# SAGE layers 1 and 2: leaky ReLU taken from the dense product in PSUM, with a four-slot half-bank ring and a scaled bias

A Trainium2 kernel in raw Bass, reviewed for correctness before it was run.

## The reference

~~~python
import numpy as np
import jax
import jax.numpy as jnp
def _softmax(x, axis=-1):
    return jax.nn.softmax(x, axis=axis)
def _gelu(x):
    return jax.nn.gelu(x, approximate=True)
def _silu(x):
    return jax.nn.silu(x)
def _sigmoid(x):
    return jax.nn.sigmoid(x)
def _layernorm(x, axis=-1, eps=1e-05):
    m = jnp.mean(x, axis=axis, keepdims=True)
    v = jnp.var(x, axis=axis, keepdims=True)
    return (x - m) / jnp.sqrt(v + eps)
def _scatter_add(tgt, idx, src, axis=0):
    return tgt.at[idx].add(src)
def _segment_sum(src, seg, n):
    return jax.ops.segment_sum(src, seg, n)
kernel_name = 'mk_gnn_preln_d2_gnn_r32_9a9099'
def setup_inputs(seed: int=0):
    np.random.seed(seed)
    _w = jnp.asarray
    def _rec_inputs():
        import jax
        import jax.numpy as jnp
        _gk = jax.random.key(seed)
        x = -0.0003713 + 1 * jax.random.normal(jax.random.fold_in(_gk, 1), (50000, 128), jnp.float32)
        _s = jax.random.randint(jax.random.fold_in(_gk, 2), (25000,), 0, 50000, jnp.int32)
        _d = jax.random.randint(jax.random.fold_in(_gk, 3), (25000,), 0, 50000, jnp.int32)
        _loop = jnp.arange(50000, dtype=jnp.int32)
        src = jnp.concatenate([_s, _d, _loop])
        dst = jnp.concatenate([_d, _s, _loop])
        _o = jnp.argsort(dst, stable=True)
        src = src[_o]
        dst = dst[_o]
        edge_attr_64 = -5.16925e-05 + 1.00005 * jax.random.normal(jax.random.fold_in(_gk, 11), (1650000, 64), jnp.float32)
        return (x, src, dst, edge_attr_64)
    x, src, dst, edge_attr_64 = _rec_inputs()
    def _L0_gnn_setup():
        import jax, jax.numpy as jnp
        import numpy as np
        N_NODES = 3125
        N_EDGES = 50000
        IN_CH = 128
        HID_CH = 128
        NEG_SLOPE = 0.01
        key = jax.random.key(seed)
        ks = jax.random.split(key, 8)
        scale_in = 1.0 / np.sqrt(IN_CH)
        scale_h = 1.0 / np.sqrt(HID_CH)
        return {'x': jax.random.normal(ks[0], (N_NODES, IN_CH), dtype=jnp.float32), 'edge_index': jax.random.randint(ks[1], (2, N_EDGES), 0, N_NODES, dtype=jnp.int64), 'Wl1': jax.random.normal(ks[2], (HID_CH, IN_CH), dtype=jnp.float32) * scale_in, 'bl1': jnp.zeros((HID_CH,), dtype=jnp.float32), 'Wr1': jax.random.normal(ks[3], (HID_CH, IN_CH), dtype=jnp.float32) * scale_in, 'Wlh': jax.random.normal(ks[4], (2, HID_CH, HID_CH), dtype=jnp.float32) * scale_h, 'blh': jnp.zeros((2, HID_CH), dtype=jnp.float32), 'Wrh': jax.random.normal(ks[5], (2, HID_CH, HID_CH), dtype=jnp.float32) * scale_h}
    _L0_gnn_all = _L0_gnn_setup()
    _L0_gnn_in = {k: v for k, v in _L0_gnn_all.items() if k in ('Wl1', 'bl1', 'Wr1', 'Wlh', 'blh', 'Wrh')}
    del _L0_gnn_all
    def _L1_gnn_setup():
        import jax, jax.numpy as jnp
        import numpy as np
        NEG_SLOPE = 0.2
        key = jax.random.key(seed)
        ks = jax.random.split(key, 10)
        N, E, D, ED = (3125, 50000, 128, 64)
        x = jax.random.normal(ks[0], (N, D), dtype=jnp.float32)
        edge_index = jax.random.randint(ks[1], (2, E), 0, N, dtype=jnp.int32)
        edge_attr = jax.random.normal(ks[2], (E, ED), dtype=jnp.float32)
        s = 1.0 / np.sqrt(D)
        W = jax.random.normal(ks[3], (D, D), dtype=jnp.float32) * s
        att_src = jax.random.normal(ks[4], (D,), dtype=jnp.float32) * s
        att_dst = jax.random.normal(ks[5], (D,), dtype=jnp.float32) * s
        bias = jnp.zeros((D,), dtype=jnp.float32)
        We = jax.random.normal(ks[6], (ED, D), dtype=jnp.float32) / np.sqrt(ED)
        be = jnp.zeros((D,), dtype=jnp.float32)
        return {'x': x, 'edge_index': edge_index, 'edge_attr': edge_attr, 'W': W, 'att_src': att_src, 'att_dst': att_dst, 'bias': bias, 'We': We, 'be': be}
    _L1_gnn_all = _L1_gnn_setup()
    _L1_gnn_in = {k: v for k, v in _L1_gnn_all.items() if k in ('W', 'att_src', 'att_dst', 'bias', 'We', 'be')}
    del _L1_gnn_all
    return {'x': x, 'src': src, 'dst': dst, 'edge_attr_64': edge_attr_64, 'L0_gnn_Wl1': _L0_gnn_in['Wl1'], 'L0_gnn_bl1': _L0_gnn_in['bl1'], 'L0_gnn_Wr1': _L0_gnn_in['Wr1'], 'L0_gnn_Wlh': _L0_gnn_in['Wlh'], 'L0_gnn_blh': _L0_gnn_in['blh'], 'L0_gnn_Wrh': _L0_gnn_in['Wrh'], 'L1_gnn_W': _L1_gnn_in['W'], 'L1_gnn_att_src': _L1_gnn_in['att_src'], 'L1_gnn_att_dst': _L1_gnn_in['att_dst'], 'L1_gnn_bias': _L1_gnn_in['bias'], 'L1_gnn_We': _L1_gnn_in['We'], 'L1_gnn_be': _L1_gnn_in['be']}
def reference(x, src, dst, edge_attr_64, L0_gnn_Wl1, L0_gnn_bl1, L0_gnn_Wr1, L0_gnn_Wlh, L0_gnn_blh, L0_gnn_Wrh, L1_gnn_W, L1_gnn_att_src, L1_gnn_att_dst, L1_gnn_bias, L1_gnn_We, L1_gnn_be):
    import jax
    import jax.numpy as jnp
    def _L0_gnn_ref(x, edge_index, Wl1, bl1, Wr1, Wlh, blh, Wrh):
        import jax, jax.numpy as jnp
        import numpy as np
        N_NODES = 3125
        N_EDGES = 50000
        IN_CH = 128
        HID_CH = 128
        NEG_SLOPE = 0.01
        N = x.shape[0]
        src = edge_index[0]
        dst = edge_index[1]
        deg = jax.ops.segment_sum(jnp.ones_like(dst, dtype=x.dtype), dst, num_segments=N)
        inv_deg = (1.0 / jnp.maximum(deg, 1.0))[:, None]
        def sage_conv(h, Wl, b, Wr):
            agg = jax.ops.segment_sum(h[src], dst, num_segments=N) * inv_deg
            return agg @ Wl.T + b + h @ Wr.T
        h = jax.nn.leaky_relu(sage_conv(x, Wl1, bl1, Wr1), NEG_SLOPE)
        for i in range(Wlh.shape[0]):
            h = jax.nn.leaky_relu(sage_conv(h, Wlh[i], blh[i], Wrh[i]), NEG_SLOPE)
        return h
    def _L1_gnn_ref(x, edge_index, edge_attr, W, att_src, att_dst, bias, We, be):
        import jax, jax.numpy as jnp
        import numpy as np
        NEG_SLOPE = 0.2
        N = x.shape[0]
        edge_feat = edge_attr @ We + be
        h = x @ W
        loop = jnp.arange(N, dtype=edge_index.dtype)
        src = jnp.concatenate([edge_index[0], loop])
        dst = jnp.concatenate([edge_index[1], loop])
        a_s = h @ att_src
        a_d = h @ att_dst
        e = jax.nn.leaky_relu(a_s[src] + a_d[dst], NEG_SLOPE)
        seg_max = jax.ops.segment_max(e, dst, num_segments=N)
        e = jnp.exp(e - seg_max[dst])
        denom = jax.ops.segment_sum(e, dst, num_segments=N)
        alpha = e / (denom[dst] + 1e-16)
        out = jax.ops.segment_sum(h[src] * alpha[:, None], dst, num_segments=N)
        return out + bias
    edge_index = jnp.stack([src, dst])
    h = jnp.maximum(_layernorm(x, axis=-1), 0.0)
    x = x + _L0_gnn_ref(h, edge_index, L0_gnn_Wl1, L0_gnn_bl1, L0_gnn_Wr1, L0_gnn_Wlh, L0_gnn_blh, L0_gnn_Wrh)
    h = jnp.maximum(_layernorm(x, axis=-1), 0.0)
    x = x + _L1_gnn_ref(h, edge_index, edge_attr_64, L1_gnn_W, L1_gnn_att_src, L1_gnn_att_dst, L1_gnn_bias, L1_gnn_We, L1_gnn_be)
    return x
_drawn_inputs = setup_inputs
def setup_inputs(seed=0):
    import zlib
    import numpy as np
    out = dict(_drawn_inputs(seed))
    spreads = {'L0_gnn_bl1': (0.0, 0.1),
     'L0_gnn_blh': (0.0, 0.1),
     'L1_gnn_bias': (0.0, 0.1),
     'L1_gnn_be': (0.0, 0.1)}
    factors = {'L1_gnn_att_dst': 3.175}
    for name, (base, spread) in spreads.items():
        noise = np.random.default_rng([zlib.crc32(name.encode()), seed]).standard_normal(out[name].shape)
        drawn = base * np.exp(spread * noise) if base else spread * noise
        out[name] = jnp.asarray(drawn.astype(out[name].dtype))
    for name, factor in factors.items():
        out[name] = (out[name] * factor).astype(out[name].dtype)
    return out
~~~

## The kernel before

This version passed the check below.

Parts that the change does not touch are left out, as marked.

~~~python
import concourse.bass as bass
from concourse import mybir
from contextlib import ExitStack
F32 = mybir.dt.float32
BF16 = mybir.dt.bfloat16
I32 = mybir.dt.int32
ALU = mybir.AluOpType
ACT = mybir.ActivationFunctionType
AX = mybir.AxisListType
P = 128
N = 50000
E = 100000
D = 128
TILE = 2 * P
NG = -(-N // TILE)
NPAD = NG * TILE
TAIL = N - (NG - 1) * TILE
BEYOND = 1 << 20
NW = 3
SG = 4
NSG = NG // SG
SW = 2 * SG + 1
WG = 16
GW = 2 * WG + 1
GROUPS = -(-NG // WG)
LAST_W = 2 * (NG - (GROUPS - 1) * WG) + 1
NWIN = (GROUPS - 1) * GW + LAST_W
GROUP_ROWS = WG // 2
RUN = 5 * P
FRONT = P
HWIN = 5
GJ = SG * TILE // P
GTAIL = N - (NSG - 1) * SG * TILE
GR = 7
GAHEAD = 5
LNR = 4
BEHIND = 2
MOVES = 8
MOVES_S = 9
HALF = NG // 2
UNROLL = 12
WRING = UNROLL // SG * SW
MRING = 2 * SW
RING = 4
DEEP = 12
GRING = UNROLL // SG
NRING = 6
OWN = 7
SOON = 6
EARLY = 2 * SOON + 1
NT = -(-N // P)
NE = -(-E // P)
TAIL_T = N - (NT - 1) * P
NAT_P, NAT = 125, 800
CW = 132
FAR = float(1 << 18)
NOWHERE = -1000.0
BIG = 2.0 ** 126
CUT = 2.0 ** 100
LAYERS = 3
EP = (E // (RUN + 1) + 2) * (RUN + 1)
# ... lines 62 to 103 left out
AT = {"rows": 3, "net": 27, "moves": 4, "flag": 30, "idx": 38}
# ... lines 105 to 124 left out
def build(nc, x, src, dst, wl1, bl1, wr1, wlh, blh, wrh, w_gat, att_s, att_d, bias, out):
    ctx = ExitStack()
    with ctx:
        def sb(name, shape, dt=F32):
            return ctx.enter_context(nc.sbuf_tensor(name, shape, dt))
        def sem(name):
            return ctx.enter_context(nc.semaphore(name))
        tab = [nc.dram_tensor(f"tab{i}", [NPAD, D], F32).ap() for i in range(2)]
        turned = [nc.dram_tensor(f"turned{i}", [NG * P, TILE], F32).ap() for i in range(2)]
        inv_d = nc.dram_tensor("inv_d", [NG, TILE], F32).ap()
        packed = nc.dram_tensor("packed", [FRONT + NG * RUN + P], I32).ap()
        gen_h = nc.dram_tensor("gen_h", [NT * P, CW], F32).ap()
        gen_s = nc.dram_tensor("gen_s", [NT * P, CW], F32).ap()
        edges = [nc.dram_tensor(f"edges{i}", [EP], I32).ap() for i in range(2)]
        tab_c = nc.dram_tensor("tab_c", [NPAD, CW], F32).ap()
        x1_d = nc.dram_tensor("x1_d", [NPAD, D], F32).ap()
        ident = sb("ident", [P, P])
        ones = sb("ones", [P, P])
        iota_i = sb("iota_i", [P, RUN], I32)
        iota = sb("iota", [P, RUN])
        iota_b = sb("iota_b", [P, TILE], BF16)
        part_i = sb("part_i", [P, 2], I32)
        part = sb("part", [P, 2])
        thr = sb("thr", [P, 2])
        eps = sb("eps", [P, 1])
        w_raw = sb("w_raw", [P, 7, P])
        wcat = sb("wcat", [P, LAYERS, 2 * D])
        w_t = sb("w_t", [P, P])
        wg = sb("wg", [P, D + 2])
        att = sb("att", [P, 2])
        b_bc = sb("b_bc", [P, LAYERS + 1, D])
        b_col = sb("b_col", [P, LAYERS - 1])
        d_nat = sb("d_nat", [NAT_P, NAT], I32)
        d_nxt = sb("d_nxt", [NAT_P, NAT], I32)
        s_nat = sb("s_nat", [NAT_P, NAT], I32)
        cmp_n = sb("cmp_n", [NAT_P, NAT])
        cmp_m = sb("cmp_m", [NAT_P, NAT])
        first = sb("first", [NAT_P, P])
        pad = sb("pad", [2, (EP - E) // 2], I32)
        row_d = sb("row_d", [HALF, 2, NAT], I32)
        row_i = sb("row_i", [HALF, 2], I32)
        row_c = sb("row_c", [HALF, 2])
        in_row = sb("in_row", [HALF, 2])
        e_first = sb("e_first", [HALF, 2])
        start_i = sb("start_i", [HALF, 2], I32)
        run_s = sb("run_s", [HALF, 2, RUN + 1], I32)
        run_d = sb("run_d", [HALF, 2, RUN + 1], I32)
        own_w = sb("own_w", [P, DEEP * 2 * CW])
# ... lines 173 to 218 left out
        agg_t = sage[:, 2816:3840].rearrange("p (r e) -> p r e", r=RING)
        new_t = sage[:, 3840:5632].rearrange("p (v e) -> p v e", v=OWN)
        new_h = sage[:, 5632:6656].rearrange("p (r j d) -> p r j d", r=RING, j=2)
        w_out = sage[:, 6656:8448].rearrange("p (v j d) -> p v j d", v=OWN, j=2)
# ... lines 223 to 283 left out
        wide = spare[:, 788:916]
        same = spare[:, 916:1044]
        tmp = spare[:, 1044:1172]
        g1 = sb("g1", [P, 8])
        w_idx = sb("w_idx", [P, 1], I32)
        g_x = spare[:, 1172:1300]
        g_x1 = spare[:, 1300:1428]
        g_x1b = spare[:, 1428:1556]
        g_h = spare[:, 1556:1684]
        g_t = spare[:, 1684:1940]
        g_st = sb("g_st", [P, 6])
        g_mv = sb("g_mv", [P, 2])
        g_out = spare[:, 1940:2068]
        bank = [ctx.enter_context(nc.psum_tensor(f"bank{i}", [P, 512], F32)) for i in range(8)]
        ps_agg = [None, bank[0:2], bank[0:3]]
        ps_zz = [None, bank[3:5], bank[3:5]]
        ps_own = [bank[2], bank[5]]
        ps_deg = bank[2]
        ps_n = bank[6:8]
        ps_p = bank[5:8]
        ps_y = bank[0:4]
        ps_g = bank[4:6]
        ps_z = [bank[0], bank[1], bank[3]]
        ps_e = bank[2]
        ps_o = bank[4:8]
        def pair(bk, w=D, stride=D, at=0):
            return bk[:, 0:2 * stride].rearrange("p (j w) -> p j w", j=2)[:, :, at:at + w]
        names = ("const_g const_v prep_v prep_ld nat_ld src_ld nxt_ld wt_ld row_ld run_ld "
                 "wt_ps wt_cp first_ps idx_g ix_ps front_d net_v pk_st win_ld end_v deg_v inv_st "
                 "x_ld0 x_ld1 x_ld2 x_ld3 xg0 xg1 xg2 xg3 xg4 xg5 xg6 hg0 hg1 hg2 hg3 hg4 hg5 hg6 ol0 ol1 ol2 ol3 ol4 ol5 ol6 il0 il1 il2 il3 ot_done oc_a mask_done agg_done "
                 "sum_v t_v l_v y_v w_v z_a dn_ps dn_v n_cp sq0 sq1 sq2 sq3 sq4 sq5 sq6 ln_v ln_a rs_v nmr_v h_a tr_done ht_cp dense_done wg_done g_cp st0 st1 st2 "
                 "st3 x1_v x1b_v stx0 stx1 stx2 stx3 "
                 "one_v turn cl0 cl1 cl2 cl3 cl4 cl5 cl6 cl7 cl8 cl9 cl10 cl11 cx0 cx1 cx2 cx3 cx4 cx5 cut_v sc_a zm_done "
# ... lines 317 to 319 left out
        S = {n: sem(n) for n in names}
# ... lines 321 to 335 left out
        def pair_rows(a, t):
            return a[t * TILE:(t + 1) * TILE, :].rearrange("(p j) d -> p j d", j=2)
        def kept(ph, t, ring):
            return (ph - 1) * NG + max(t - ring + 1, 0)
        def of_node(a, t):
            u, q = t // 2, t % 2
# ... lines 342 to 344 left out
        def sync_program(eng):
# ... lines 346 to 376 left out
            eng.dma_start(att[:, 1:2], att_d.rearrange("(p a) -> p a", a=1)).then_inc(wt, 16)
            for n, b in enumerate([bl1, blh[0, :], blh[1, :], bias]):
                eng.dma_start(b_bc[:, n, :], b.partition_broadcast(P)).then_inc(wt, 16)
            for l in range(LAYERS - 1):
                b = bl1 if l == 0 else blh[l - 1, :]
                eng.dma_start(b_col[:, l:l + 1], b.rearrange("(p a) -> p a", a=1)).then_inc(wt, 16)
            load_g(GAHEAD)
            for g in range(NSG):
# ... lines 385 to 398 left out
        def fast_sync(eng):
# ... lines 400 to 405 left out
            for g in range(GR):
                eng.wait_ge(S[f"hg{g}"], 16 * len(range(g, NSG, GR)))
            for ph in range(1, LAYERS + 1):
                for v in range(OWN):
                    wait(eng, S[f"sq{v}"], 16 * (ph - 1) * (NG // OWN))
                def load(g):
                    if ph > 1:
                        wait(eng, S["dense_done" if ph < LAYERS else "agg_done"], kept(ph, g.t, OWN))
                        eng.dma_start(own_t[:, g.v, :], turned[(ph - 1) % 2][g.t * P:(g.t + 1) * P, :]
                                      ).then_inc(S[f"ol{g.v}"], 16)
                    if ph < LAYERS:
                        wait(eng, S["t_v"], kept(ph, g.t, RING))
                        eng.dma_start(inv_b[:, g.r, :], inv_d[g.t, :].partition_broadcast(P)
                                      ).then_inc(S[f"il{g.r}"], 16)
# ... lines 420 to 544 left out
        def fast_gpsimd(eng, moments):
# ... lines 546 to 558 left out
            for ph in range(1, LAYERS + 2):
                ka = (ph - 1) * NG
                if ph == 1:
                    for g in range(GR):
                        eng.wait_ge(S[f"hg{g}"], 16 * len(range(g, NSG, GR)))
                for r in range(RING):
                    wait(eng, S[f"st{r}"], 16 * ((ph - 1) * NG // RING))
                table = tab[(ph - 1) % 2] if ph <= LAYERS else tab_c
                width = D if ph <= LAYERS else CW
                def gathers(s):
                    if not s.there or (ph == 1 and s.t < SOON):
                        return
                    if ph <= LAYERS:
                        wait(eng, S["agg_done"], ka + s.t - DEEP + 1)
                    else:
                        wait(eng, S["pv_done"], s.t - DEEP + 1)
# ... lines 575 to 584 left out
        def scalar_program(eng):
# ... lines 586 to 593 left out
            for g in range(NSG + 1):
                if g == GAHEAD:
                    weights()
                if g < NSG:
                    eng.wait_ge(S["ln_v"], 3 * (g + 1))
                    eng.activation(std_g[:, g % LNR, :], half_m[:, g % LNR, :], ACT.Sqrt, bias=eps[:, 0:1], scale=0.25
                                   ).then_inc(S["ln_a"], 1)
                o = g - 1
                if o >= 0:
                    eng.wait_ge(S["nmr_v"], o + 1)
                    for j in range(GJ):
                        a = eng.activation(x_g[:, o % GR, j * D:(j + 1) * D], x_g[:, o % GR, j * D:(j + 1) * D],
                                           ACT.Relu, bias=nmr_g[:, o % LNR, j:j + 1], scale=rstd_g[:, o % LNR, j:j + 1])
                    a.then_inc(S["h_a"], 1)
            eng.wait_ge(S["flag_rdy"], 1)
# ... lines 609 to 613 left out
        def fast_scalar(eng):
            def norm_scale(g, k):
                eng.wait_ge(S["ln_v"], 2 * NSG + 1 + k + 1)
                eng.activation(std[:, g.b, 0:2], mv[:, g.b, 0:2, 1], ACT.Sqrt, bias=eps[:, 0:1]
                               ).then_inc(S["ln_a"], 1)
            def norm(g, k, to, tile, at):
                eng.wait_ge(S["nmr_v"], 1 + k + 1)
                for j in range(2):
                    a = eng.activation(to[:, j, :], tile[:, at, j, :], ACT.Relu,
                                       bias=nmr[:, g.b, j:j + 1], scale=rstd[:, g.b, j:j + 1])
                a.then_inc(S["h_a"], 1)
            def store_t(o, ph):
                if ph == 1:
                    eng.wait_ge(S["l_v"], o.t + 1)
                    of = new_t[:, o.v, :]
                else:
                    eng.wait_ge(S["w_v"], o.t + 1)
# ... lines 631 to 636 left out
            eng.wait_ge(S["ln_v"], 3 * NSG + 1)
            eng.activation(std_f[:, :], mv_f[:, :, 1], ACT.Sqrt, bias=eps[:, 0:1]).then_inc(S["ln_a"], 1)
            eng.wait_ge(S["nmr_v"], NSG + 1)
            for t in range(SOON):
                s = Step(None, t)
                for w in s.new:
                    at = rows[:, s.win[w], 0:D]
                    m = eng.activation(at, at, ACT.Relu, bias=nmr_f[:, s.w + w:s.w + w + 1],
                                       scale=rstd_f[:, s.w + w:s.w + w + 1])
                m.then_inc(S["h_a"], 1)
            for ph in range(1, LAYERS):
                ka = (ph - 1) * NG
                def phase(s):
                    for o in ahead(s, 2):
                        if ph == 1 and o.there:
                            eng.wait_ge(S["ot_done"], o.t + 1)
                            wait(eng, S["dense_done"], o.t - OWN + 1)
                            eng.activation(own_t[:, o.v, :].rearrange("p (n j) -> p j n", j=2),
                                           pair(ps_own[o.b], D, D), ACT.Copy).then_inc(S["oc_a"], 1)
                    o = s.at(-4)
                    if o.there:
                        eng.wait_ge(S["dense_done"], ka + o.t + 1)
                        wait(eng, S["tr_done"], kept(ph, o.t, OWN))
                        if ph == 1:
                            wait(eng, S[f"sq{o.v}"], 16 * o.uses(OWN))
                        else:
                            wait(eng, S[f"sq{o.v}"], 16 * (NG // OWN))
                        eng.activation(new_t[:, o.v, :], ps_zz[ph][o.t % len(ps_zz[ph])][:, 0:TILE], ACT.Identity,
                                       bias=b_col[:, ph - 1:ph]).then_inc(S["z_a"], 1)
                    o = s.at(-8)
                    if o.there:
                        if ph == 1:
                            eng.wait_ge(S["tr_done"], o.t + 1)
                            wait(eng, S[f"st{o.r}"], 16 * o.uses(RING))
                            eng.activation(new_h[:, o.r, :, :], pair(ps_n[o.b], D, D), ACT.Copy).then_inc(S["n_cp"], 1)
                            store_t(o, ph)
                    if s.at(-9).there:
                        store_h(s.at(-9), ph)
                    if ph > 1 and s.at(-9).there:
                        store_t(s.at(-9), ph)
                steps(eng, 9, phase)
            ka = (LAYERS - 1) * NG
            for v in range(OWN):
                eng.wait_ge(S[f"sq{v}"], 16 * (LAYERS - 1) * (NG // OWN))
            for r in range(RING):
                eng.wait_ge(S[f"st{r}"], 16 * (LAYERS - 1) * (NG // RING))
            def phase_3(s):
                o = s.at(-1)
                if o.there:
                    eng.wait_ge(S["agg_done"], ka + o.t + 1)
                    wait(eng, S["x1_v"], o.t - 1)
                    eng.activation(act[:, o.b, :, :].rearrange("p j d -> p (j d)"), ps_y[o.t % len(ps_y)][:, 0:TILE],
                                   ACT.Copy, scale=0.01).then_inc(S["z_a"], 1)
                o = s.at(-3)
                if o.there:
                    wait(eng, S["tr_done"], ka + o.t - 1)
                    norm(o, NSG + o.t, h_c[:, o.b, :, :], x1, o.r)
                if s.at(-2).there:
                    norm_scale(s.at(-2), NSG + s.t - 2)
                o = s.at(-5)
                if o.there:
                    eng.wait_ge(S["tr_done"], ka + o.t + 1)
                    wait(eng, S["wg_done"], o.t - 1)
                    eng.activation(h_t[:, o.b, :], ps_n[o.b][:, 0:TILE], ACT.Copy).then_inc(S["ht_cp"], 1)
# ... lines 701 to 712 left out
            def phase_c(s):
                if s.there:
# ... lines 715 to 717 left out
                    for w in s.new:
                        a, b = columns(s, w)
                        m = eng.activation(score[:, s.mw[w], a:b], cut[:, s.win[w], a:b], ACT.Identity,
                                           bias=rows[:, s.win[w], D:D + 1])
                    m.then_inc(S["sc_a"], 1)
                o = s.at(-1)
                if o.there:
                    eng.wait_ge(S["mx_v"], o.t + 1)
                    wait(eng, S["br_done"], o.uses(SG) - 1)
                    eng.activation(node_of[:, o.n, :], ps_z[o.t % 3][:, :], ACT.Identity, scale=1.0 / CUT,
                                   bias=ones[:, 0:1]).then_inc(S["mt_a"], 1)
                    if s.k == 0:
                        eng.wait_ge(S["fs_v"], 10 * o.uses(SG) + 5)
                        eng.activation(pself[:, :], dself[:, :], ACT.Exp).then_inc(S["pf_a"], 1)
                o = s.at(-7)
                if o.there:
                    eng.wait_ge(S["hs_v"], 4 * o.uses(SG) + 4)
                    wait(eng, S["pv_done"], o.t - SG - 2)
                    for w in o.parts:
                        a, b = part_columns(o.k, w)
                        m = eng.activation(prob[:, o.mw[w], a:b], cut[:, o.win[w], a:b], ACT.Exp,
                                           bias=ed[:, o.g, 2 * o.k + w:2 * o.k + w + 1])
                    m.then_inc(S["pr_a"], 1)
            for r in range(RING):
# ... lines 742 to 770 left out
        def fast_tensor(eng):
            eng.wait_ge(S["wg_cp"], 1)
            eng.wait_ge(S["idx_g"], 2)
            def sums(s, ph):
                eng.wait_ge(S["mask_done"], (ph - 1) * NG + s.t + 1)
                wait(eng, S["t_v"], kept(ph, s.t, len(ps_agg[ph])))
                rows_there(eng, s, ph)
                if ph == 1 and s.t < SOON:
                    eng.wait_ge(S["h_a"], NSG + s.t + 1)
                to = ps_agg[ph][s.t % len(ps_agg[ph])]
                for w, a, b in ((1, 0, TILE), (0, 0, P), (2, P, TILE)):
                    c = a if w == 1 else P - a
# ... lines 783 to 785 left out
            for ph in range(1, LAYERS):
                ka = (ph - 1) * NG
                def phase(s):
                    for o in ahead(s, 3):
                        if ph == 1 and o.there:
                            eng.wait_ge(S[f"x_ld{o.r}"], 16 * (o.uses(RING) + 1))
                            wait(eng, S["oc_a"], o.t - 1)
                            for j in range(2):
                                m = eng.transpose(ps_own[o.b][:, j * P:(j + 1) * P], xin[:, o.r, j, :], ident[:, :])
                            m.then_inc(S["ot_done"], 1)
                    if s.there:
                        sums(s, ph)
                    o = s.at(-3)
                    if o.there:
                        own_there(eng, o, ph)
                        eng.wait_ge(S["t_v"], ka + o.t + 1)
                        wait(eng, S["z_a"], kept(ph, o.t, len(ps_zz[ph])))
                        to = ps_zz[ph][o.t % len(ps_zz[ph])][:, 0:TILE]
                        eng.matmul(to, wcat[:, ph - 1, D:2 * D], own_t[:, o.v, :], start=True, stop=False)
                        eng.matmul(to, wcat[:, ph - 1, 0:D], agg_t[:, o.r, :], start=False, stop=True
                                   ).then_inc(S["dense_done"], 1)
                    o = s.at(-7)
                    if o.there:
                        eng.wait_ge(S["l_v"], ka + o.t + 1)
                        if ph == 1:
                            wait(eng, S["n_cp"], kept(ph, o.t, 2))
                            for j in range(2):
                                m = eng.transpose(ps_n[o.b][:, j * P:(j + 1) * P],
                                                  new_t[:, o.v, :].rearrange("p (n j) -> p j n", j=2)[:, j, :],
                                                  ident[:, :])
                        else:
                            wait(eng, S["w_v"], o.t - len(ps_p) + 1)
                            for j in range(2):
                                m = eng.matmul(ps_p[o.t % len(ps_p)][:, j * TILE:(j + 1) * TILE], new_t[:, o.v, j * P:(j + 1) * P],
                                               wcat[:, LAYERS - 1, :], start=True, stop=True)
                        m.then_inc(S["tr_done"], 1)
                steps(eng, 7, phase)
                if ph == 1:
                    eng.wait_ge(S["oc_a"], NG)
                    for q in range(2):
                        for j in range(2):
                            at = (2 * q + j) * HALF
                            m = eng.transpose(ps_deg[:, at:at + HALF], deg[:, q, j * P:(j + 1) * P], ident[0:HALF, 0:HALF])
                    m.then_inc(S["dn_ps"], 1)
                    eng.wait_ge(S["t_v"], NG)
                    eng.wait_ge(S["z_a"], NG)
                    eng.wait_ge(S["dn_v"], 1)
            ka = (LAYERS - 1) * NG
            eng.wait_ge(S["t_v"], ka)
            eng.wait_ge(S["z_a"], ka)
            eng.wait_ge(S["n_cp"], ka)
            eng.wait_ge(S["w_v"], NG)
            def phase_3(s):
                if s.there:
                    own_there(eng, s, LAYERS)
                    wait(eng, S["y_v"], s.t - len(ps_y) + 1)
                    to = ps_y[s.t % len(ps_y)]
                    eng.matmul(to[:, 0:TILE], ident[:, :], own_t[:, s.v, :], start=True, stop=False)
                    eng.wait_ge(S["mask_done"], ka + s.t + 1)
                    rows_there(eng, s, LAYERS)
                    for j in range(2):
                        for n in range(2):
                            m = eng.matmul(to[:, j * D:(j + 1) * D], mask[:, s.mw[j + n], (1 - n) * P:(2 - n) * P],
                                           rows[:, s.win[j + n], 0:D], start=False, stop=(j == 1 and n == 1))
                    m.then_inc(S["agg_done"], 1)
# ... lines 851 to 869 left out
            def phase_c(s):
# ... lines 871 to 889 left out
                if o.there and s.k == 0:
# ... lines 891 to 893 left out
                    for w in range(SW):
                        for h in (w - 1, w):
                            if 0 <= h < 2 * SG:
                                f = o.at(h // 2 - SG + 1)
                                at = (h % 2) * TILE + (w - h) * P
                                m = eng.matmul(ps_e[:, 6 * w:6 * w + 6], node_of[:, f.n, at:at + P],
                                               adm_b[:, h, :, :].rearrange("p v k -> p (v k)"),
                                               start=(h == max(w - 1, 0)), stop=(h == min(w, 2 * SG - 1)))
                    m.then_inc(S["br_done"], 1)
            steps(eng, 8, phase_c)
        def vector_program(eng):
# ... lines 905 to 934 left out
            for q in range(2):
                op(eng.tensor_scalar(cmp_n[0:HALF, 0:NAT_P], bank[7][0:HALF, 0:NAT_P], thr[0:HALF, q:q + 1], None,
                                     ALU.is_lt))
                op(eng.tensor_reduce(row_c[:, q:q + 1], cmp_n[0:HALF, 0:NAT_P], AX.X, ALU.add))
            op(eng.tensor_scalar(row_c[:, :], row_c[:, :], -1.0, 0.0, ALU.add, ALU.max))
            op(eng.tensor_copy(row_i[:, :], row_c[:, :]))
            eng.sem_inc(S["prep_v"], 1)
# ... lines 942 to 996 left out
            op(eng.tensor_scalar(over[:, :], half_n[:, :], float(-P), None, ALU.add))
            op(eng.tensor_tensor_scan(lead[:, 1:5], over[:, :], zero4[:, :], 0.0, ALU.add, ALU.max))
            op(eng.tensor_copy(carry[:, 0:1], lead[:, 4:5]))
            op(eng.tensor_reduce(carry[:, 1:2], over[:, :], AX.X, ALU.add))
# ... lines 1001 to 1011 left out
            for k in range(far - 1, 0, -1):
                to = came[:, 0:1] if k > 1 else lead[:, 0:1]
                op(eng.tensor_tensor(came[:, 1:2], prev[:, 3 * k - 2:3 * k - 1], came[:, 0:1], ALU.add))
                op(eng.tensor_tensor(came[:, 1:2], came[:, 1:2], prev[:, 3 * k - 3:3 * k - 2], ALU.max))
                op(eng.tensor_tensor(to, came[:, 1:2], later[:, k:k + 1], ALU.mult))
            groups(1)
            op(eng.tensor_copy(n7[:, 4:5], prev[:, 2:3]))
            op(eng.tensor_tensor_scan(lead[:, 1:5], over[:, :], zero4[:, :], lead[:, 0:1], ALU.add, ALU.max))
            op(eng.tensor_copy(n7[:, 1:4:2], half_n[:, 0:4:2]))
            op(eng.tensor_copy(n7[:, 5:7], stat[0:HALF, 3:5]))
# ... lines 1022 to 1024 left out
            op(eng.tensor_tensor(slice_f[:, :], slice_f[:, :], off7[:, :], ALU.subtract))
            op(eng.tensor_scalar(slice_i[:, :], slice_f[:, :], 0.0, None, ALU.max))
            op(eng.tensor_scalar(over5[:, :], lead[:, :], float(P), None, ALU.is_gt))
            op(eng.tensor_reduce(stat[0:HALF, 5:6], over5[:, :], AX.X, ALU.add))
# ... lines 1029 to 1085 left out
            for to, frm, less in ((idx, bank[2], 0.0), (dcol, bank[3], -1.0)):
                view = to[:, :].rearrange("p (g w) -> p g w", w=GW)
                by = frm[:, 0:HWIN * HALF].rearrange("p (k u) -> p u k", k=HWIN)
                for o in range(GROUP_ROWS):
                    n = len(range(o, HALF, GROUP_ROWS))
                    op(eng.tensor_scalar(view[:, 0:n, 4 * o:4 * o + 4], by[:, o:HALF:GROUP_ROWS, 0:4], less, None,
                                         ALU.add))
# ... lines 1093 to 1111 left out
        def fast_vector(eng, op, bits, move, close_up):
# ... lines 1113 to 1118 left out
            def stats_end(g, k):
                eng.wait_ge(S["bn_v"], k + 1)
                if g.i is not None:
                    eng.sem_inc(S["turn_v"], 1)
                for j in range(2):
                    m = eng.bn_aggr(mv[:, g.b, j, :], bst[:, j, :])
                m.then_inc(S["ln_v"], 1)
            def scale(g, k):
                eng.wait_ge(S["ln_a"], 1 + k + 1)
                wait(eng, S["h_a"], SOON + k - 1)
                eng.reciprocal(rstd[:, g.b, 0:2], std[:, g.b, 0:2]).then_inc(S["rs_v"], 1)
            def shift(g, k):
                eng.wait_ge(S["rs_v"], 1 + k + 1)
                eng.scalar_tensor_tensor(nmr[:, g.b, 0:2], mv[:, g.b, 0:2, 0], -1.0, rstd[:, g.b, 0:2], ALU.mult,
                                         ALU.mult).then_inc(S["nmr_v"], 1)
            for b in range(AT["moves"], MOVES_S - 1):
                close_up(ends, b)
            for t in range(SOON):
                s = Step(None, t)
                rows_there(eng, s, 1)
                for w in s.new:
                    m = eng.bn_stats(st_f[:, s.w + w, :], rows[:, s.win[w], 0:D])
            op(m)
            for w in range(EARLY):
                m = eng.bn_aggr(mv_f[:, w, :], st_f[:, w, :])
            m.then_inc(S["ln_v"], 1)
            bits(ends, MOVES_S - 1)
            eng.wait_ge(S["ln_a"], NSG + 1)
            eng.reciprocal(rstd_f[:, :], std_f[:, :]).then_inc(S["rs_v"], 1)
            eng.wait_ge(S["rs_v"], NSG + 1)
            eng.scalar_tensor_tensor(nmr_f[:, :], mv_f[:, :, 0], -1.0, rstd_f[:, :], ALU.mult, ALU.mult
# ... lines 1150 to 1152 left out
            op(eng.tensor_tensor(deg[:, :, 1:TILE], ends[:, :, 1:TILE], ends[:, :, 0:TILE - 1], ALU.subtract))
            op(eng.tensor_scalar(deg[:, :, :], deg[:, :, :], 1.0, 1.0, ALU.add, ALU.max))
            op(eng.reciprocal(in_tile[:, :, 0:TILE], deg[:, :, :]))
            eng.sem_inc(S["deg_v"], 1)
# ... lines 1157 to 1167 left out
            def mask_part(g, ph, w):
                if g.there:
                    if w == 0:
                        wait(eng, S["agg_done"], kept(ph, g.t, 8))
                    masks(g, mask, iota, "mask_done", w, None)
            def with_own(o, ph):
                ka = (ph - 1) * NG
                eng.wait_ge(S["agg_done"], ka + o.t + 1)
                own_there(eng, o, ph)
                ps = ps_agg[ph][o.t % len(ps_agg[ph])][:, 0:TILE]
                eng.tensor_tensor(ps, ps, own_t[:, o.v, :], ALU.add).then_inc(S["sum_v"], 1)
            def mean(o, ph):
                eng.wait_ge(S["sum_v"], (ph - 1) * NG + o.t + 1)
                eng.wait_ge(S[f"il{o.r}"], 16 * ((ph - 1) * (NG // RING) + o.uses(RING) + 1))
                wait(eng, S["dense_done"], kept(ph, o.t, RING))
                ps = ps_agg[ph][o.t % len(ps_agg[ph])][:, 0:TILE]
                eng.tensor_tensor(agg_t[:, o.r, :], ps, inv_b[:, o.r, :], ALU.mult
                                  ).then_inc(S["t_v"], 1)
            def leaky(at):
                eng.scalar_tensor_tensor(at, at, 0.01, at, ALU.mult, ALU.max).then_inc(S["l_v"], 1)
            def table_rows(f):
                eng.wait_ge(S["tr_done"], NG + f.t + 1)
                eng.wait_ge(S[f"st{f.r}"], 16 * (NG // RING + f.uses(RING)))
                eng.tensor_tensor(new_h[:, f.r, :, :], pair(ps_p[f.t % len(ps_p)], D, TILE),
                                  b_bc[:, LAYERS - 1, :].unsqueeze(1).to_broadcast([P, 2, D]), ALU.add
                                  ).then_inc(S["n_cp"], 1)
            def weigh(f):
                eng.wait_ge(S["n_cp"], NG + f.t + 1)
                wait(eng, S[f"sq{f.v}"], 16 * (NG // OWN + f.uses(OWN)))
                for j, n in enumerate(of_node(deg_n, f.t)):
                    m = eng.scalar_tensor_tensor(w_out[:, f.v, j, :], ps_p[f.t % len(ps_p)][:, j * TILE + D:(j + 1) * TILE], n,
                                                 new_h[:, f.r, j, :], ALU.mult, ALU.add)
                m.then_inc(S["w_v"], 1)
            for ph in range(1, LAYERS):
                def phase(s):
# ... lines 1203 to 1205 left out
                            for w in range(NW):
                                mask_part(g, ph, w)
                    if o.there:
                        with_own(o, ph)
                    mask_part(s.at(3), ph, 0)
                    f = s.at(-8)
                    if ph > 1 and f.there:
                        table_rows(f)
                    mask_part(s.at(3), ph, 1)
                    mask_part(s.at(3), ph, 2)
                    if o.there:
                        mean(o, ph)
                    f = s.at(-5)
                    if f.there:
                        eng.wait_ge(S["z_a"], (ph - 1) * NG + f.t + 1)
                        leaky(new_t[:, f.v, :])
                    f = s.at(-8)
                    if ph > 1 and f.there:
                        weigh(f)
                if ph > 1:
                    eng.wait_ge(S["dn_ps"], 1)
                    op(eng.tensor_copy(deg_n[:, :, :].rearrange("p k u -> p (k u)"), ps_deg[:, 0:4 * HALF]))
                    op(eng.reciprocal(inv_n[:, :, :], deg_n[:, :, :]))
                    eng.sem_inc(S["dn_v"], 1)
                steps(eng, 5 if ph == 1 else 8, phase)
            for r in range(RING):
                eng.wait_ge(S[f"st{r}"], 16 * (LAYERS - 1) * (NG // RING))
            for v in range(OWN):
                eng.wait_ge(S[f"sq{v}"], 16 * (LAYERS - 1) * (NG // OWN))
            eng.memset(g_c[:, :, :, D + 2:CW], 1.0).then_inc(S["one_v"], 1)
            def phase_3(s):
                ka = (LAYERS - 1) * NG
                f = s.at(-2)
                if s.t == 0:
# ... lines 1240 to 1243 left out
                if f.there:
                    eng.wait_ge(S["z_a"], ka + f.t + 1)
                    y = act[:, f.b, :, :].rearrange("p j d -> p (j d)")
                    eng.tensor_tensor(y, ps_y[f.t % len(ps_y)][:, 0:TILE], y, ALU.max).then_inc(S["y_v"], 1)
                mask_part(s.at(3), LAYERS, 1)
                if f.there:
# ... lines 1250 to 1261 left out
                if b.there:
                    scale(b, NSG + b.t)
                    wait(eng, S[f"stx{b.r}"], 16 * b.uses(RING))
                    eng.tensor_tensor(x1b[:, b.r, :, :], x1[:, b.r, :, :],
# ... lines 1266 to 1271 left out
            def phase_c(s):
# ... lines 1273 to 1283 left out
                if front:
# ... lines 1285 to 1292 left out
                    eng.wait_ge(S["mx_v"], o.t + 1)
                    eng.tensor_tensor(top[:, :], mx[:, :], oc[:, :, D], ALU.max).then_inc(fs, 1)
                    wait(eng, S["pf_a"], o.uses(SG))
                    eng.tensor_tensor(zs[:, 1, :], oc[:, :, D], oc[:, :, D + 1], ALU.add)
# ... lines 1297 to 1302 left out
                if front:
                    eng.wait_ge(fs, base + 2)
                    eng.scalar_tensor_tensor(adm[:, :, 1], zs[:, 0, :], 0.2, zs[:, 0, :], ALU.mult, ALU.max
                                             ).then_inc(fs, 1)
                    eng.scalar_tensor_tensor(lead_s[:, :], zs[:, 1, :], 0.2, zs[:, 1, :], ALU.mult, ALU.max
                                             ).then_inc(fs, 1)
                cut_part(s.at(2), 2)
# ... lines 1310 to 1355 left out
                if s.there:
                    eng.wait_ge(S["zm_done"], s.t + 1)
                    eng.tensor_reduce(mx[:, 2 * s.k:2 * s.k + 2], ps_z[s.t % 3][:, :].rearrange("p (j e) -> p j e", j=2),
                                      AX.X, ALU.max).then_inc(S["mx_v"], 1)
                if back:
                    eng.wait_ge(hs, at + 1)
# ... lines 1362 to 1372 left out
                if back:
                    eng.wait_ge(hs, at + 2)
                    eng.scalar_tensor_tensor(el[:, :], ez[:, :], 0.2, ez[:, :], ALU.mult, ALU.max).then_inc(hs, 1)
                if r.there:
                    m = eng.scalar_tensor_tensor(res[:, r.r, 1, :], part_o[:, 1, :], rden[:, 1:2],
# ... lines 1378 to 1384 left out
        NODE_V, NODE_M, NODE_A = (4, 5, 5, 12, 12), (0, 2, 2, 4, 0), (2, 1, 1, 4, 1)
# ... lines 1386 to 1463 left out
        def general_scalar(eng):
            v_base = m_base = 0
            for ph in range(LAYERS + 2):
                vn = NODE_V[ph]
                mn = NODE_M[ph]
                if ph == LAYERS + 1:
                    with eng.Fori(0, NE) as i:
                        eng.wait_ge(S["ge_v"], i * 18 + (8 * NE * LAYERS + 16))
                        eng.activation(g1[:, 6:7], g1[:, 5:6], ACT.Exp).then_inc(S["ge_a"], 1)
                        eng.activation(same[:, :], tmp[:, :], ACT.Exp, bias=g1[:, 4:5], accum_out=g1[:, 7:8]
                                       ).then_inc(S["ge_a"], 1)
                        eng.wait_ge(S["ge_m"], i * 4 + (2 * NE * LAYERS + 3))
                        eng.activation(wide[:, :], bank[2][:, 0:P], ACT.Copy).then_inc(S["ge_a"], 1)
                def body(t, n):
# ... lines 1478 to 1483 left out
                    if ph == 0:
                        v_at(2)
                        a(eng.activation(g1[:, 0:1], g_mv[:, 1:2], ACT.Sqrt, bias=eps[:, 0:1]))
                        v_at(4)
                        a(eng.activation(g_node[:, 0:D], g_x[:, :], ACT.Relu, bias=g1[:, 2:3], scale=g1[:, 1:2]))
# ... lines 1489 to 1672 left out
_INS = ['x', 'src', 'dst', 'L0_gnn_Wl1', 'L0_gnn_bl1', 'L0_gnn_Wr1', 'L0_gnn_Wlh', 'L0_gnn_blh', 'L0_gnn_Wrh',
        'L1_gnn_W', 'L1_gnn_att_src', 'L1_gnn_att_dst', 'L1_gnn_bias']
def kernel(**inputs):
# ... lines 1676 to 1681 left out
    for name in _INS:
        a = _np.ascontiguousarray(inputs[name])
        arrays[f"in_{name}"] = a
        args.append(nc.dram_tensor(f"in_{name}", a.shape, _mybir.dt.from_np(a.dtype), kind="ExternalInput").ap())
    args.append(nc.dram_tensor("out_0", (N, D), _mybir.dt.float32, kind="ExternalOutput").ap())
# ... lines 1687 to 1689 left out
~~~

## The change

The leaky ReLU of the first two SAGE layers is split between two engines. ScalarE writes `0.01*(z+b)` to `new_t` using a prescaled bias `b_low`, and VectorE then takes the maximum of that and `z+b`, reading `z` straight from PSUM, so its instruction has one SBUF tensor input instead of two. Because the dense product must now live until VectorE has read it, `ps_zz` grows from two slots to four by using both halves of banks 3 and 4, and TensorE waits on `l_v` instead of `z_a` before it reuses a slot.

~~~diff
--- before.py
+++ after.py
@@ -153,8 +153,9 @@
         wg = sb("wg", [P, D + 2])
         att = sb("att", [P, 2])
         b_bc = sb("b_bc", [P, LAYERS + 1, D])
         b_col = sb("b_col", [P, LAYERS - 1])
+        b_low = sb("b_low", [P, LAYERS - 1])
         d_nat = sb("d_nat", [NAT_P, NAT], I32)
         d_nxt = sb("d_nxt", [NAT_P, NAT], I32)
         s_nat = sb("s_nat", [NAT_P, NAT], I32)
         cmp_n = sb("cmp_n", [NAT_P, NAT])
@@ -295,9 +296,9 @@
         g_mv = sb("g_mv", [P, 2])
         g_out = spare[:, 1940:2068]
         bank = [ctx.enter_context(nc.psum_tensor(f"bank{i}", [P, 512], F32)) for i in range(8)]
         ps_agg = [None, bank[0:2], bank[0:3]]
-        ps_zz = [None, bank[3:5], bank[3:5]]
+        ps_zz = [b[:, at:at + TILE] for at in (0, TILE) for b in bank[3:5]]
         ps_own = [bank[2], bank[5]]
         ps_deg = bank[2]
         ps_n = bank[6:8]
         ps_p = bank[5:8]
@@ -660,10 +661,10 @@
                         if ph == 1:
                             wait(eng, S[f"sq{o.v}"], 16 * o.uses(OWN))
                         else:
                             wait(eng, S[f"sq{o.v}"], 16 * (NG // OWN))
-                        eng.activation(new_t[:, o.v, :], ps_zz[ph][o.t % len(ps_zz[ph])][:, 0:TILE], ACT.Identity,
-                                       bias=b_col[:, ph - 1:ph]).then_inc(S["z_a"], 1)
+                        eng.activation(new_t[:, o.v, :], ps_zz[o.t % len(ps_zz)], ACT.Identity,
+                                       bias=b_low[:, ph - 1:ph], scale=0.01).then_inc(S["z_a"], 1)
                     o = s.at(-8)
                     if o.there:
                         if ph == 1:
                             eng.wait_ge(S["tr_done"], o.t + 1)
@@ -798,10 +799,10 @@
                     o = s.at(-3)
                     if o.there:
                         own_there(eng, o, ph)
                         eng.wait_ge(S["t_v"], ka + o.t + 1)
-                        wait(eng, S["z_a"], kept(ph, o.t, len(ps_zz[ph])))
-                        to = ps_zz[ph][o.t % len(ps_zz[ph])][:, 0:TILE]
+                        wait(eng, S["l_v"], kept(ph, o.t, len(ps_zz)))
+                        to = ps_zz[o.t % len(ps_zz)]
                         eng.matmul(to, wcat[:, ph - 1, D:2 * D], own_t[:, o.v, :], start=True, stop=False)
                         eng.matmul(to, wcat[:, ph - 1, 0:D], agg_t[:, o.r, :], start=False, stop=True
                                    ).then_inc(S["dense_done"], 1)
                     o = s.at(-7)
@@ -827,13 +828,13 @@
                             at = (2 * q + j) * HALF
                             m = eng.transpose(ps_deg[:, at:at + HALF], deg[:, q, j * P:(j + 1) * P], ident[0:HALF, 0:HALF])
                     m.then_inc(S["dn_ps"], 1)
                     eng.wait_ge(S["t_v"], NG)
-                    eng.wait_ge(S["z_a"], NG)
+                    eng.wait_ge(S["l_v"], NG)
                     eng.wait_ge(S["dn_v"], 1)
             ka = (LAYERS - 1) * NG
             eng.wait_ge(S["t_v"], ka)
-            eng.wait_ge(S["z_a"], ka)
+            eng.wait_ge(S["l_v"], ka)
             eng.wait_ge(S["n_cp"], ka)
             eng.wait_ge(S["w_v"], NG)
             def phase_3(s):
                 if s.there:
@@ -1130,8 +1131,9 @@
             def shift(g, k):
                 eng.wait_ge(S["rs_v"], 1 + k + 1)
                 eng.scalar_tensor_tensor(nmr[:, g.b, 0:2], mv[:, g.b, 0:2, 0], -1.0, rstd[:, g.b, 0:2], ALU.mult,
                                          ALU.mult).then_inc(S["nmr_v"], 1)
+            op(eng.tensor_scalar(b_low[:, :], b_col[:, :], 0.01, None, ALU.mult))
             for b in range(AT["moves"], MOVES_S - 1):
                 close_up(ends, b)
             for t in range(SOON):
                 s = Step(None, t)
@@ -1182,10 +1184,11 @@
                 wait(eng, S["dense_done"], kept(ph, o.t, RING))
                 ps = ps_agg[ph][o.t % len(ps_agg[ph])][:, 0:TILE]
                 eng.tensor_tensor(agg_t[:, o.r, :], ps, inv_b[:, o.r, :], ALU.mult
                                   ).then_inc(S["t_v"], 1)
-            def leaky(at):
-                eng.scalar_tensor_tensor(at, at, 0.01, at, ALU.mult, ALU.max).then_inc(S["l_v"], 1)
+            def leaky(f, ph):
+                eng.scalar_tensor_tensor(new_t[:, f.v, :], ps_zz[f.t % len(ps_zz)], b_col[:, ph - 1:ph],
+                                         new_t[:, f.v, :], ALU.add, ALU.max).then_inc(S["l_v"], 1)
             def table_rows(f):
                 eng.wait_ge(S["tr_done"], NG + f.t + 1)
                 eng.wait_ge(S[f"st{f.r}"], 16 * (NG // RING + f.uses(RING)))
                 eng.tensor_tensor(new_h[:, f.r, :, :], pair(ps_p[f.t % len(ps_p)], D, TILE),
@@ -1217,9 +1220,9 @@
                         mean(o, ph)
                     f = s.at(-5)
                     if f.there:
                         eng.wait_ge(S["z_a"], (ph - 1) * NG + f.t + 1)
-                        leaky(new_t[:, f.v, :])
+                        leaky(f, ph)
                     f = s.at(-8)
                     if ph > 1 and f.there:
                         weigh(f)
                 if ph > 1:
~~~

## The check

The check is the build for the chip, then a run in the instruction-level simulator with its race detector on. The run must end, and the outputs must be finite and agree with the reference within bounds. The ways it can end:

A. it passes
B. a data race: two accesses to the same memory (SBUF, PSUM or DRAM) that nothing orders, a PSUM bank conflict among them
C. a semaphore race: a wait that different increments can meet, or an increment or clear that is not ordered with a wait and can change what the wait sees
D. deadlock or hang: instructions wait on each other for ever, whether the build finds the cycle, the simulator stops, or the run times out
E. NaN or inf turns up in an output or on the way
F. wrong values: finite, but they differ from the reference by more than the check allows
G. a read of memory that was never written or still holds another tile's data, or an access out of bounds
H. the build refuses the kernel: no space, an operand or instruction that the hardware rules do not allow, or a check of the builder such as low-precision accumulation
I. the chip stops the program with an error

## The review, before the run

**PSUM ring `ps_zz` (least trusted).** The new list is bank3[0:256], bank4[0:256], bank3[256:512], bank4[256:512]. Tile t therefore shares its bank with tile t-2 and its slot with tile t-4.

- TensorE writes the slot. ScalarE reads it for `z_a`, then VectorE reads it in `leaky` for `l_v`.
- The guard is `wait(eng, S["l_v"], kept(ph, o.t, len(ps_zz)))`, which is (ph-1)*196 + max(t-3, 0). It proves that tile t-4 has been read and says nothing about t-2.
- The old guard, `z_a` with a ring of 2, proved that the last reader of the same bank had finished.

Concrete case: dense(2), phase 1.
- The `l_v` threshold is 0, so the guard asks for nothing. The matmul writes the upper half of bank 3.
- Tile 0 sits in the lower half of bank 3. ScalarE reads it at its step 4 (`s.at(-4)`), and VectorE reads it in `leaky` at its step 5 (`s.at(-5)`).

Indirect orders that might close this:
- `t_v >= 3` needs mean(2). The lag of `mean` is in lines left out. At a lag of 1 or 2, mean(2) is issued at VectorE step 3 or 4, before leaky(0).
- sums(5) precedes dense(2) on TensorE and waits for mean(3), at step 4 or 5. Inside a step, `mean` comes before `leaky`, so leaky(0) is still not implied.
- leaky(0) is VectorE's first wait on `z_a`, so z(0) is not ordered before dense(2) either.
- The TensorE transposes wait on `l_v` only for tile `s.at(-7)`, which is older.

The gap repeats in steady state. dense(t) is unordered against z(t-2) and leaky(t-2), and z(t) on ScalarE is unordered against leaky(t-2) on VectorE. All are in one bank and on all 128 partitions.

The Trainium skill's PSUM page says two engines in one bank and quadrant collide even at disjoint columns, reads against reads included, and that guards must go by bank. Elsewhere the kernel keeps in-flight slots in different banks: `ps_agg`, `ps_own`, `ps_n`, and a whole bank for the small `ps_e`.

**Accumulation bits.** `start=True` clears the bits of the whole bank, but the two matmuls of a tile are adjacent in TensorE order. No other group is open in banks 3 and 4. Stored data in the other half survives. Safe.

**Slot reuse at the same address.** leaky(t-4) is awaited before dense(t), and VectorE waits for `z_a` before `leaky`. 196 is a multiple of 4, and phase 2 starts from `l_v >= 196`. Safe.

**Handover to phase 3.** `ps_y` uses bank 3 and `ps_g` uses bank 4. The drain now waits for `l_v` to reach 392, matching one increment per tile over two phases. Safe.

**Deadlock.** dense(t) needs leaky(t-4), which needs z(t-4) and dense(t-4). All are earlier work, so there is no cycle.

**`b_low`.** It is written once by VectorE through `op`, before any `t_v`. ScalarE reads it after `dense_done`, which follows `t_v`, so that read is ordered. The load of `b_col` is probably covered through the weight preparation and the many `ln_a` waits. Those lines are hidden, so a small doubt remains.

**`new_t`.** The in-place `leaky` still waits for `z_a`. The guards on `tr_done` and `sq` are unchanged.

**Operands.** `scalar_tensor_tensor` has one PSUM tensor, one SBUF tensor and a [P,1] pointer scalar. `weigh` already uses that shape. The extra SBUF is 8 bytes of data per partition.

**Numerics.** max(z+b, 0.01z+0.01b) is leaky ReLU with slope 0.01, differing from the old form only by rounding.

The main uncertainty is whether the detector judges PSUM by bank or by bytes. By bytes, the halves are disjoint and nothing else stands out.

A 0.23, B 0.67, C 0.02, D 0.02, E 0.01, F 0.02, G 0.01, H 0.02, I 0.00

Forecast: B

## The result

The version failed with a data race.

~~~text
PsumBankConflict: PSUM bank conflict (core 0): PE WRITE(bank3) and the earlier Activation READ(bank3) both use PSUM bank 3, partitions 0-31, and nothing orders them: the earlier instruction is Activation instruction #472 and engine PE is only synchronized with Activation instructions through #471. Two engines may not access one 2048-byte PSUM bank within the same 32-partition quadrant at the same time, reads included and whether or not their bytes overlap (here partitions 0-127 on Activation and 0-127 on PE): the bank is one single-ported RAM per partition and the hardware does not arbitrate. On trn2 the NEFF runs to completion and NRT reports TRAINIUM_NC_ERROR_TYPE_PSUM_COLLISION (NRT_EXEC_COMPLETED_WITH_ERR, code 1004), a colliding read can return corrupted data and a colliding Activation or DVE write is mostly dropped; measured for every pairing of a PE write, an Activation read or write and a DVE read or write in one block, clean across quadrants and across banks. Order the two with a semaphore wait, or put them on different banks. (neuron-cc's scheduler fences such pairs, in a pass concourse does not run; Tile serializes the accesses to each PSUM bank.)
Prior Instruction I-11595 : ACT Activation wait:S[dense_done]>=1 out=[dt.float32@sage_set+3840:[[8960, 128], [1, 256]]] in=[dt.float32@bank3_set:[[512, 128], [1, 256]], dt.float32@b_low_set:[[2, 128], [1, 1]], 0.01, 0] func=ActivationFunctionType.Identity  update:S[z_a]++1
Current Instruction I-21959 :  PE Matmult wait:S[t_v]>=3 out=[dt.float32@bank3_set+256:[[512, 128], [1, 256]]] in=[dt.float32@sage_set+512:[[8960, 128], [1, 256]], dt.float32@wcat_set+128:[[768, 128], [1, 128]]] start_tensor_calc=True stop_tensor_calc=False tile_size=(128, 128) tile_position=(0, 0) 
~~~

## The repair

A later version passed the same check. Against the failing version:

~~~diff
--- before.py
+++ after.py
@@ -291,19 +291,19 @@
         g_x1 = spare[:, 1300:1428]
         g_x1b = spare[:, 1428:1556]
         g_h = spare[:, 1556:1684]
         g_t = spare[:, 1684:1940]
         g_st = sb("g_st", [P, 6])
         g_mv = sb("g_mv", [P, 2])
         g_out = spare[:, 1940:2068]
         bank = [ctx.enter_context(nc.psum_tensor(f"bank{i}", [P, 512], F32)) for i in range(8)]
         ps_agg = [None, bank[0:2], bank[0:3]]
-        ps_zz = [b[:, at:at + TILE] for at in (0, TILE) for b in bank[3:5]]
+        ps_zz = [b[:, 0:TILE] for b in bank[3:5]]
         ps_own = [bank[2], bank[5]]
         ps_deg = bank[2]
         ps_n = bank[6:8]
         ps_p = bank[5:8]
         ps_y = bank[0:4]
         ps_g = bank[4:6]
         ps_z = [bank[0], bank[1], bank[3]]
         ps_e = bank[2]
         ps_o = bank[4:8]
@@ -1202,32 +1202,32 @@
                                                  new_h[:, f.r, j, :], ALU.mult, ALU.add)
                 m.then_inc(S["w_v"], 1)
             for ph in range(1, LAYERS):
                 def phase(s):
                     o = s.at(-1)
                     if s.t == 0:
                         for g in (s, s.at(1), s.at(2)):
                             for w in range(NW):
                                 mask_part(g, ph, w)
+                    f = s.at(-5)
+                    if f.there:
+                        eng.wait_ge(S["z_a"], (ph - 1) * NG + f.t + 1)
+                        leaky(f, ph)
                     if o.there:
                         with_own(o, ph)
                     mask_part(s.at(3), ph, 0)
                     f = s.at(-8)
                     if ph > 1 and f.there:
                         table_rows(f)
                     mask_part(s.at(3), ph, 1)
                     mask_part(s.at(3), ph, 2)
                     if o.there:
                         mean(o, ph)
-                    f = s.at(-5)
-                    if f.there:
-                        eng.wait_ge(S["z_a"], (ph - 1) * NG + f.t + 1)
-                        leaky(f, ph)
                     f = s.at(-8)
                     if ph > 1 and f.there:
                         weigh(f)
                 if ph > 1:
                     eng.wait_ge(S["dn_ps"], 1)
                     op(eng.tensor_copy(deg_n[:, :, :].rearrange("p k u -> p (k u)"), ps_deg[:, 0:4 * HALF]))
                     op(eng.reciprocal(inv_n[:, :, :], deg_n[:, :, :]))
                     eng.sem_inc(S["dn_v"], 1)
                 steps(eng, 5 if ph == 1 else 8, phase)
~~~

## Which parts matter

Each of these was run through the same check:

- only the part of the repair at lines 300 to 300 (from `ps_zz = [b[:, at:at + TILE] for at in (0, TILE) for b in bank[3:5]]`) of the failing version: passed the check
- only the part of the repair at lines 1211 to 1211 (from `if o.there:`) of the failing version: failed with a data race, as before
- only the part of the repair at lines 1221 to 1224 (from `f = s.at(-5)`) of the failing version: failed with a data race, as before

## Why

The fault is the pairing of two lines. `ps_zz = [b[:, at:at + TILE] for at in (0, TILE) for b in bank[3:5]]` gives four slots but only two banks: tiles 0 and 2 both lie in bank 3, in its lower and upper half. The guard `wait(eng, S["l_v"], kept(ph, o.t, len(ps_zz)))` counts slots, so it protects tile t-4 and ignores tile t-2, which holds the same bank.

**The pair in the message.** The PE matmul carries `wait:S[t_v]>=3` and writes `bank3_set+256`. From `ka + o.t + 1` with ka = 0, it belongs to tile 2 of phase 1. The Activation carries `wait:S[dense_done]>=1`, reads bank 3 from column 0 and takes its bias from `b_low`, so it is the ScalarE read of tile 0.

**What TensorE has waited for by then.** dense(2) is issued at TensorE step 5.
- Its own `l_v` threshold is max(2 - 3, 0) = 0, which asks for nothing.
- `t_v >= 3` means mean(2). The repair's context shows `o = s.at(-1)`, so mean(2) falls in VectorE step 3.
- sums(5), earlier in the same TensorE step, asks for `t_v >= 4`, which is mean(3) in VectorE step 4.
- VectorE first waits on `z_a` just before `leaky` for tile 0, at step 5. No wait on `t_v` up to here carries the ScalarE read with it.
- The closest link to ScalarE is `wait(eng, S["oc_a"], o.t - 1)`. If `ahead(s, 3)` yields tile s+3 and `ahead(s, 2)` tile s+2 (`ahead` is not printed), TensorE step 5 waits for `oc_a >= 7`. That is the copy of tile 6 at ScalarE step 4. In that step the copy comes just before the `ps_zz` read of tile 0. This fits the tool's "only synchronized with Activation instructions through #471", with the read being #472.

The columns are disjoint, but the rule goes by bank and quadrant, so the pair is a conflict.

**The repair.** The run of parts decides: the line `ps_zz = [b[:, 0:TILE] for b in bank[3:5]]` passes alone. It puts one tile in each bank. It also changes `len(ps_zz)` to 2, so the guard becomes (ph-1)*196 + max(t-1, 0). dense(2) now waits for `l_v >= 1`, which is leaky(0), and leaky(0) itself waited for `z_a >= 1`. Both readers of tile t-2 are finished before tile t overwrites its bank. ScalarE's read of tile t follows dense(t), so it also follows leaky(t-2). This is real ordering, not a silenced check.

Moving `leaky` to the front of the VectorE step is not needed to remove the race. Each half of the move alone still fails with a data race, although those halves are incomplete edits: one issues `leaky` twice per tile and the other not at all. The whole move with the four half-bank slots kept was not run. By the count above it would still leave dense(2) unordered, because mean(3) is in VectorE step 4 and leaky(0) in step 5. The move plausibly shortens TensorE's wait for `l_v`, but no timing is shown.

Keeping four slots and raising the guard to a distance of two tiles should also order the pair (not run), but it would gain nothing over two slots. The evidence does not show which later pairs the checker would have reported.

## On a chip

It can do harm on a chip: the Trainium skill's page "PSUM — Partial Sum Buffer" says that accesses by two engines to one bank and quadrant at the same time are not arbitrated, raise `PSUM_COLLISION`, and mostly return wrong data to a colliding reader, even at disjoint columns. In the reported pair that reader is ScalarE's scaled read of the previous tile in the bank. Whether the two instructions would really overlap in time is not shown, since nothing was run on a chip.

## The review in hindsight

The review was right. The step that decided it was to read the slot list as banks ("Tile t therefore shares its bank with tile t-2 and its slot with tile t-4") and then put numbers into the guard for dense(2). It named the same bank, the same tile and the same reader as the tool.

It has one real gap. It wrote "z(0) is not ordered before dense(2) either" after going through `t_v`, `sums`, `leaky` and the `l_v` transposes, but it never followed `wait(eng, S["oc_a"], o.t - 1)`. That is a direct wait of TensorE on ScalarE in the same phase, and so the likeliest line to have closed the gap. Counted out under the usual reading of `ahead`, it stops one instruction short, because in ScalarE's step the `oc_a` copy precedes the `ps_zz` read. The conclusion held, but this suspicion was left open.

The doubt over whether the detector judges by bank or by bytes is settled by the message: "whether or not their bytes overlap".

## What to carry to other kernels

When a PSUM ring is enlarged by cutting banks into halves, recount the guard in banks: the reuse distance that must be ordered is the distance between tiles in one bank, not between tiles in one slot. Check every engine that reads or writes the bank, disjoint columns included. Before calling a pair unordered, follow each direct wait between the two engines and compare its place in the producer's step with the access in question; a wait that ends one instruction early does not order that access.
